# A change to a kernel

A Trainium2 kernel in raw Bass. Each change is traced through the code before it is run; then its result is given, and at the end why.

## The inputs

The reference program's inputs, by name, type and shape:

~~~text
x: float32 [8, 256, 512]
ctx_2048: float32 [8, 256, 512]
mask_BxS2_ff1: float32 [8, 256]
L0_xattn_Wq: float32 [512, 512]
L0_xattn_bq: float32 [512]
L0_xattn_Wk: float32 [512, 512]
L0_xattn_bk: float32 [512]
L0_xattn_Wv: float32 [512, 512]
L0_xattn_bv: float32 [512]
L0_xattn_Wqf: float32 [64, 32]
L0_xattn_Wkf: float32 [64, 32]
L0_xattn_Wo: float32 [512, 512]
L0_xattn_bo: float32 [512]
L0_ffn_w_gate: float32 [2048, 512]
L0_ffn_w_up: float32 [2048, 512]
L0_ffn_w_down: float32 [512, 2048]
L0_ffn_subln_weight: float32 [2048]
~~~

## The kernel

This version passes the check below. Parts that the changes do not touch are left out, as marked.

~~~python
from contextlib import ExitStack
from itertools import groupby
import numpy as np
import concourse.bass as bass
from concourse import mybir
from concourse.alu_op_type import AluOpType as ALU
ACT = mybir.ActivationFunctionType
F32 = mybir.dt.float32
F32R = mybir.dt.float32r
BF16 = mybir.dt.bfloat16
AX_X = mybir.AxisListType.X
P = 128
NB = 8
T = 256
H = 512
KC = H // P
NP = 8
FI = 2048
HF = FI // 2
VW = 66
VP = 68
NT = NB * T // P
WARM = 13
TERNARY_AFTER = ((2, "kv"), (3, "values"), (5, "values"))
Y_ON_DVE = tuple(range(32))
YK_ON_DVE = (30,)
YB_ON_ACT = (27, 28, 29, 31)
HIGH_BANKS = (27, 29, 31)
HALVED = (14, 15)
TAIL = "D9 G12.0:a Q0123 K MG12.0:b,G12.1,D10 S0 S1 G13.0 G13.1 G14.0 G14.1 G15.0 G15.1 B012345 D11 D12 D13 D14 D15"
MAGIC = 12582912.0
COST = {
    "pe": {"kT#.#.#.#": 0.1135, "v#.#.#.#": 0.2285, "kf#.#.#": 0.118, "kv#.#.#.#": 0.06, "qT#.#.#.#": 0.117, "qf#.#.#.#": 0.118,
           "pr#.#.#": 0.229, "at#.#.#": 0.0475, "G#.#": 0.2157, "G#.#.#.#": 0.2157, "U#.#": 0.2157, "U#.#.#.#": 0.2157, "D#.#": 0.2157,
           "oT#.#": 0.109, "xT#.#": 0.109},
    "act": {
        "R#": 0.91, "RR#": 0.96, "Wk.hi#": 0.54, "Wo.hi#": 0.96, "Wq.hi#": 0.96, "Wv.hi#": 0.54, "ctx#.hi#": 0.95, "feat.hi": 0.43,
        "fpad.hi": 0.33, "kT#.#.hi": 0.36, "kv#.#": 0.2, "kvh#.even": 0.33, "kvh#.odd": 0.34, "oT#.hi": 0.49,
        "qT#.#.copy": 0.36, "qT#.#.hi": 0.36, "qf#.#.hi": 0.48, "w#.#.abs": 1.91, "w#.#.fma": 1.99, "xT#.hi": 0.48, "xq#.m": 0.71,
        "yk#": 1.15, "zz#": 1.05,
    },
    "dve": {
        "Wk.lo#": 0.61, "Wo.lo#": 1.16, "Wq.lo#": 1.14, "Wv.lo#": 0.67, "Y#": 1.13, "Z#": 1.14, "am#": 0.6, "ctx#.lo#": 1.13,
        "dn#.#": 0.08, "feat.lo": 0.36, "fpad.lo": 0.34, "kT#.#.lo": 0.39, "kf#.#.rows": 0.67, "kvl#.even": 0.34, "kvl#.odd": 0.34,
        "ln#.#.agg": 0.09, "ln#.#.bst": 0.6, "oT#.lo": 0.6, "on#.#": 0.34, "qT#.#.lo": 0.39, "qf#.#.lo": 0.6, "rd#.#": 0.11, "sx#": 0.12,
        "sy#": 0.08, "v#.#.rows": 0.61, "w#.#.min": 1.14, "w#.#.tern": 0.6, "w#.mean": 0.06, "w#.scale": 0.14, "w#.sum": 0.07, "x#.#": 0.6,
        "xT#.lo": 0.6, "xm#": 0.46, "xn#": 0.46, "xq#.b": 0.33, "y#": 0.66, "y#.#": 0.39, "yb#": 0.6, "yk#": 0.72, "ym#": 1.13,
        "zeros": 0.24,
    },
    "pool": {
        "CW": 0.25, "Y#": 2.33, "c#": 0.22, "cc#": 0.1, "cm#": 0.03, "crs#": 0.18, "kk#": 0.1, "kvh#": 1.5, "kvl#": 1.52,
        "ln#.#.rstd": 0.53, "ln#.#.var": 0.1, "mx#": 0.29, "ones": 0.09, "rs#": 0.47, "so#": 0.16, "ss#": 0.11, "sx#": 0.25, "sxi#": 0.2,
        "syi#": 0.22, "ve#": 0.17, "xbo#": 1.44,
    },
}
LAND = {"xqT#": 2.5, "yqT#": 4.3, "yqT#.#": 3.2}
SLACK = 0.1
URGENT = {}
HOLDS = ("Y", "xbo", "kvh", "kvl")
HELD = ("kk", "kvl", "xn", "xm", "yb", "yk")
def kind(name):
    return "".join("#" if d else "".join(g) for d, g in groupby(name, str.isdigit))
class Plan:
    def __init__(self):
        self.steps = []
        self.index = {}
    def add(self, lane, name, cost, waits, fn, dma=None):
        waits = [w for w in waits if w]
        assert name not in self.index, name
        self.index[name] = len(self.steps)
        self.steps.append((lane, name, cost, waits, fn, dma))
        return name
# ... lines 73 to 78 left out
        for i, (lane, _, _, waits, _, _) in enumerate(self.steps):
# ... lines 80 to 95 left out
        before = list(missing)
# ... lines 97 to 157 left out
        at = {}
# ... lines 159 to 195 left out
        def sync(e):
            run("sp", e)
            e.wait_ge(dma_sems["out"], issued["out"])
        block.sync(sync)
def xattn_bitffn_kernel(nc, x_d, ctx_d, wk_d, wv_d, wq_d, wo_d, feat_d, small_d, bv_d, bo_d, g_d, wg_d, wu_d, wd_d, out_d):
    pl = Plan()
    add = pl.add
    dma_names = ["xqT0", "xqT1", "xqT2", "yqT0", "yqT1", "yqT2", "yqT3"] + [f"yqH{i}.{hh}" for i in HALVED for hh in range(2)]
    with ExitStack() as es:
        def sb(name, shape, dt):
            return es.enter_context(nc.sbuf_tensor(name, shape, dt))
        ps = es.enter_context(nc.psum_tensor("ps", [P, 8, 512], F32))
        small = sb("small", [P, 152], F32)
        eye, bq, bk, mask = small[:, 0:128], small[:, 128:132], small[:, 132:136], small[:, 136:152]
        kvc = sb("kvc", [P, NB, NP, 33], F32)
        cm = sb("cm", [P, 4], F32)
        wsum = sb("wsum", [P, 12], F32)
        wst = sb("wst", [P, 16], F32)
        st = sb("st", [P, 2, NT, 6], F32)
        mv = sb("mv", [P, 2, NT, 2], F32)
        lnv = sb("lnv", [P, 2, NT], F32)
        rstd = sb("rstd", [P, 2, NT], F32)
        tk = sb("tk", [P, 18, NT], F32)
        dn = sb("dn", [P, 2, 16], F32)
        rd = sb("rd", [P, 2, 16], F32)
        AM, SXI, SX, SX3, CC, C2, S0, S1, SS, VE, RS, CRS, M0, M1, MX, SYI, SO, KK = range(18)
        sy = sb("sy", [P, NT], F32)
        es.enter_context(nc.sbuf_tensor("pad352", [P, 88], F32, side="right"))
        fth = es.enter_context(nc.sbuf_tensor("fth", [P, 384], F32R, side="right"))
        ftl = es.enter_context(nc.sbuf_tensor("ftl", [P, 512], F32R, side="right"))
        with ExitStack() as queries:
            wqh = queries.enter_context(nc.sbuf_tensor("wqh", [P, KC, H], F32R, side="right"))
            wql = queries.enter_context(nc.sbuf_tensor("wql", [P, KC, H], F32R, side="right"))
        yqTq = es.enter_context(nc.sbuf_tensor("yqTq", [P, 16, P], BF16, side="right"))
        es.enter_context(nc.sbuf_tensor("kept", [P, 3072], F32, side="right"))
        woh = sb("woh", [P, KC, H], F32R)
        wol = sb("wol", [P, KC, H], F32R)
        qoh = sb("qoh", [P, 1024], F32R)
        qol = sb("qol", [P, 1024], F32R)
        tern = [sb(n, [P, 4 * FI], BF16) for n in ("tg", "tu", "td")]
        g_b = sb("g_b", [P, FI], F32)
        bo_b = sb("bo_b", [P, H], F32)
        xs = sb("xs", [P, NT, H], F32)
        xn = sb("xn", [P, 2, H], F32)
        top = es.enter_context(ExitStack())
        aph = top.enter_context(nc.sbuf_tensor("aph", [P, 2048], F32R))
        apl = top.enter_context(nc.sbuf_tensor("apl", [P, 2048], F32R))
        with ExitStack() as early:
            def sbk(name, shape, dt):
                return early.enter_context(nc.sbuf_tensor(name, shape, dt))
# ... lines 246 to 248 left out
            wkl = sbk("wkl", [P, KC, H], F32R)
            kp = sbk("kp", [P, 2, 1024], F32)
            vt = sbk("vt", [P, 4, NP, VP], F32)
            fpd = sbk("fpd", [P, 256], F32R)
            bv_b = bo_b
            fraw = kp[:, 0, 0:640]
        def sbt(name, shape, dt):
            return top.enter_context(nc.sbuf_tensor(name, shape, dt))
        kvh = sbt("kvh", [P, NP, VW], F32R)
        kvl = sbt("kvl", [P, NP, VW], F32R)
        qy = sbt("qy", [P, 1024], F32R)
        rb = sbt("rb", [P, HF], F32)
        zb = sbt("zb", [P, 3, HF], F32)
# ... lines 262 to 270 left out
        LATE = NT - 3
# ... lines 272 to 274 left out
        def zbuf(u):
            z = zuser[u]
            before = [w for w in range(u) if zuser[w] == z]
            return zbe[:, :] if z == 3 else zb[:, z, :], before[-1] if before else None
        def yqT(i):
            return yqTq[:, :, :] if i == NT - 1 else yqTe[:, i - LATE, :, :] if i in (LATE, LATE + 1) else yqT2[:, i % 2, :, :]
        def f32(ap):
            return ap.bitcast(F32)
        def dma(name, mb, waits, out, in_, sem):
            if sem not in dma_names:
                dma_names.append(sem)
            return add("sp", name, 2.9 * mb, waits, lambda e: e.dma_start(out, in_), sem)
        def mm(name, cost, waits, out, lhsT, rhs, start, stop):
            return add("pe", name, cost, waits, lambda e: e.matmul(out, lhsT, rhs, start=start, stop=stop))
        def act(name, cost, waits, out, in_, func, **kw):
            return add("act", name, cost, waits, lambda e: e.activation(out, in_, func, **kw))
        def tt(lane, name, cost, waits, out, a, b, op):
            return add(lane, name, cost, waits, lambda e: e.tensor_tensor(out, a, b, op))
        def ts(lane, name, cost, waits, out, a, s1, s2, op0, op1):
            return add(lane, name, cost, waits, lambda e: e.tensor_scalar(out, a, s1, s2, op0, op1))
        def stt(name, cost, waits, out, a, s, b, op0, op1):
            return add("dve", name, cost, waits, lambda e: e.scalar_tensor_tensor(out, a, s, b, op0, op1))
        def recip(name, cost, waits, out, a):
            return add("dve", name, cost, waits, lambda e: e.reciprocal(out, a))
        def products(tag, cost, waits, out, left, right, first=True, last=True):
            (lh, ll), (rh, rl) = left, right
            mm(tag + ".0", cost, waits, out, lh, rh, first, False)
            mm(tag + ".1", cost, [], out, lh, rl, False, False)
            return mm(tag + ".2", cost, [], out, ll, rh, False, last)
# ... lines 304 to 308 left out
        slot_user = [[], [], [], []]
        def load_slot(name, s, src):
            return dma(name, 1.0, slot_user[s], slot[s], src, f"slot{s}")
        def split(tag, s, n, hi, lo, loads, war=()):
            w = FI // n
            slot_user[s] = []
            for h in range(n):
                c = slice(w * h, w * h + w)
                waits = [loads[h % len(loads)], *war]
                hh = act(f"{tag}.hi{h}", 0.06 + w * 8.7e-4, waits, hi[:, c], slot[s][:, c], ACT.Copy)
                slot_user[s].append(tt("dve", f"{tag}.lo{h}", 0.07 + w * 1.04e-3, [hh] + waits, lo[:, c], slot[s][:, c], f32(hi[:, c]), ALU.subtract))
            return slot_user[s]
        def flat(t):
            return t[:, :, :].rearrange("p a b -> p (a b)")
        bank_user = {b: [] for b in range(8)}
        listed = []
        turn = [0]
        end1 = "at1.7.2"
        def ctx_load(b, n=1):
            w = KC * T // n
            for h in range(n):
                c = slice(w * h, w * h + w)
                dma(f"ctx{b}.in{h}", 0.5 / n, ctx_lo[b - 2] if b > 1 else [], craw[:, b % 2, c], ctx_d[b][:, c], f"ctx{b % 2}.{h}")
        def ctx_split(b, n=1):
            war = [f"v{b - 2}.1.3.2"] if b > 1 else []
            w = KC * T // n
            ctx_lo[b] = []
            for h in range(n):
                o = slice(w * h, w * h + w)
                c = slice(1024 * (b % 2) + w * h, 1024 * (b % 2) + w * h + w)
                act(f"ctx{b}.hi{h}", 0.06 + w * 8.7e-4, [f"ctx{b}.in{h}"] + war, aph[:, c], craw[:, b % 2, o], ACT.Copy)
                ctx_lo[b].append(tt("dve", f"ctx{b}.lo{h}", 0.07 + w * 1.04e-3, [f"ctx{b}.in{h}", f"ctx{b}.hi{h}"] + war, apl[:, c], craw[:, b % 2, o], f32(aph[:, c]), ALU.subtract))
        ctx_lo = {}
        cw = [slice(H * c, H * c + H) for c in range(KC)]
        def load_piece(c):
            dma(f"Wk.in{c}", 0.25, [], slot[0][:, cw[c]], wk_d[:, cw[c]], f"Wk{c}")
        def load_values(c):
            dma(f"Wv.in{c}", 0.25, [], slot[1][:, cw[c]], wv_d[:, cw[c]], f"Wv{c}")
        ctx_load(0, 4)
        for c in range(KC):
            load_piece(c)
        dma("small", 0.1, [], small[:, :], small_d, "small")
        dma("feat", 0.25, [], fraw, feat_d, "feat")
        for c in range(KC):
            load_values(c)
        dma("bv", 0.25, [], bv_b[:, :], bv_d, "bv")
        ctx_load(1)
        load_slot("Wq", 2, wq_d)
        ctx_split(0, 4)
        Wk_lo = split("Wk", 0, KC, flat(wkh), flat(wkl), [f"Wk.in{c}" for c in range(KC)])
        act("feat.hi", 0.52, ["feat"], fth[:, :], fraw[:, 0:384], ACT.Copy)
        act("fpad.hi", 0.4, ["feat"], fpd[:, :], fraw[:, 384:640], ACT.Copy)
        tt("dve", "fpad.lo", 0.4, ["fpad.hi"], ftl[:, 256:512], fraw[:, 384:640], f32(fpd[:, :]), ALU.subtract)
        tt("dve", "feat.lo", 0.4, ["feat.hi"], ftl[:, 0:256], fraw[:, 0:256], f32(fth[:, 0:256]), ALU.subtract)
        Wv_lo = split("Wv", 1, KC, flat(woh), flat(wol), [f"Wv.in{c}" for c in range(KC)])
        Wq_lo = split("Wq", 2, 2, flat(wqh), flat(wql), ["Wq"])
        dma("g", 1.0, [], g_b[:, :], g_d, "g")
        raw_d = [wg_d, wu_d, wd_d]
        chunk_slot = [3, 0, 1, 2]
        def ternary_load(w):
            for c in range(4):
                s = chunk_slot[c]
                ld = load_slot(f"w{w}.{c}", s, raw_d[w][:, c * 2048:c * 2048 + 2048])
                act(f"w{w}.{c}.abs", 1.85, [ld], tern[w][:, c * 2048:c * 2048 + 2048], slot[s], ACT.Abs, accum_out=wsum[:, 4 * w + c:4 * w + c + 1])
        def ternary(w):
            q = 4 * w
            add("dve", f"w{w}.sum", 0.07, [f"w{w}.{c}.abs" for c in range(4)],
                lambda e: e.tensor_reduce(wst[:, q:q + 1], wsum[:, q:q + 4], AX_X, ALU.add))
            total = ps[:, 6, 511:512]
            mm(f"w{w}.all", 0.25, [f"w{w}.sum", "ones"] + bank_user[6], total, wst[:, q:q + 1].broadcast_to((P, P)), vt[:, 0, 0, 32:33], True, True)
            bank_user[6] = [ts("dve", f"w{w}.mean", 0.1, [f"w{w}.all"], wst[:, q + 2:q + 3], total, 1.0 / (FI * H), 1e-5, ALU.mult, ALU.max)]
            recip(f"w{w}.scale", 0.07, [f"w{w}.mean"], wst[:, q + 3:q + 4], wst[:, q + 2:q + 3])
            for c in range(4):
                s = chunk_slot[c]
                t = tern[w][:, c * 2048:c * 2048 + 2048]
                act(f"w{w}.{c}.fma", 1.95, [f"w{w}.scale", f"w{w}.{c}.abs", "cm0"], slot[s], slot[s], ACT.Identity, scale=wst[:, q + 3:q + 4], bias=cm[:, 0:1])
                ts("dve", f"w{w}.{c}.min", 1.13, [f"w{w}.{c}.fma"], t, slot[s], MAGIC, 1.0, ALU.subtract, ALU.min)
                slot_user[s] = [f"w{w}.{c}.min"]
                add("dve", f"w{w}.{c}.tern", 0.6, [f"w{w}.{c}.min"], lambda e, t=t: e.tensor_scalar(t, t, -1.0, None, ALU.max))
        def means(b, stage):
            if (b, stage) in TERNARY_AFTER:
                w = TERNARY_AFTER.index((b, stage))
                ternary(w)
                if w < 2:
                    ternary_load(w + 1)
        Mg, Mu, Md = wst[:, 2:3], wst[:, 6:7], wst[:, 10:11]
        CW = wst[:, 12:13]
        def biased(tag, oqs, outs, k, bias, copy=None):
            for oq, src in zip(oqs, outs):
                act(f"{tag}.{oq}.hi", 0.4, [k, "small"], qoh[:, T * oq:T * oq + T], src, ACT.Identity, bias=bias[:, oq:oq + 1])
                if copy is not None:
                    act(f"{tag}.{oq}.copy", 0.4, [k, "small"], copy[:, T * oq:T * oq + T], src, ACT.Identity, bias=bias[:, oq:oq + 1])
            los = []
            copies = [f"{tag}.{oq}.copy" for oq in oqs] if copy is not None else []
            for oq, src in zip(oqs, outs):
                qs = slice(T * oq, T * oq + T)
                los.append(stt(f"{tag}.{oq}.lo", 0.4, [f"{tag}.{oqs[-1]}.hi", f"{tag}.{oq}.hi", k, "small"] + copies, qol[:, qs], src, bias[:, oq:oq + 1], f32(qoh[:, qs]), ALU.add, ALU.subtract))
            return los
        def keys(b):
            c0 = 1024 * (b % 2)
            first = b == 0
            banks = (0, 1, 2, 3) if first else (2, 2, 3, 3) if b % 2 else (0, 0, 1, 1)
            order = [(oq, kc) for kc in range(1, KC) for oq in range(4)] if first else [(oq, kc) for oq in range(4) for kc in range(KC)]
            outs = [ps[:, banks[oq], 256 * (0 if first else oq % 2):256 * (0 if first else oq % 2) + 256] for oq in range(4)]
            if first:
                for z, waits in enumerate((["ctx0.hi0", "Wk.hi0"], [ctx_lo[0][0]], [Wk_lo[0]])):
                    for oq in range(4):
                        ws = slice(P * oq, P * oq + P)
                        left, right = (wkl if z == 2 else wkh)[:, 0, ws], (apl if z == 1 else aph)[:, c0:c0 + T]
                        mm(f"kT0.{oq}.0.{z}", 0.12, waits if oq == 0 else [], outs[oq], left, right, z == 0, False)
            for oq, kc in order:
                waits = [ctx_lo[b][kc * len(ctx_lo[b]) // KC], Wk_lo[kc]]
                if kc == 0 and oq % 2 == 0:
                    waits += bank_user[banks[oq]]
                ws = slice(P * oq, P * oq + P)
                cs = slice(c0 + T * kc, c0 + T * kc + T)
                k = products(f"kT{b}.{oq}.{kc}", 0.12, waits, outs[oq], (wkh[:, kc, ws], wkl[:, kc, ws]), (aph[:, cs], apl[:, cs]), kc == 0, kc == KC - 1)
                if kc == KC - 1 and (first or oq % 2):
                    oqs = (oq,) if first else (oq - 1, oq)
                    bank_user[banks[oq]] = biased(f"kT{b}", oqs, [outs[z] for z in oqs], k, bk)
        def values(b, t):
            c0 = 1024 * (b % 2)
            out = ps[:, 4 + t, :]
            calls = []
            for kc in range(KC):
                cs = slice(c0 + T * kc + P * t, c0 + T * kc + P * t + P)
                for z in range(3):
                    def call(kc=kc, cs=cs, z=z):
                        waits = [Wv_lo[kc]] + ctx_lo[b] + (bank_user[4 + t] if kc == z == 0 else [])
                        left, right = apl if z == 2 else aph, wol if z == 1 else woh
                        last = kc == KC - 1 and z == 2
                        k = mm(f"v{b}.{t}.{kc}.{z}", 0.23, waits, out, left[:, cs], right[:, kc, :], kc == z == 0, last)
                        if last:
                            dst = vt[:, (2 * b + t) % 4, :, :].rearrange("p a (c d) -> p a c d", c=2)[:, :, :, 0:32]
                            src = out.rearrange("p (a c d) -> p a c d", a=NP, c=2)
                            bvv = bv_b[:, :].rearrange("p (a c d) -> p a c d", a=NP, c=2)
                            bank_user[4 + t] = [tt("dve", f"v{b}.{t}.rows", 0.62, [k, "bv", "ones"], dst, src, bvv, ALU.add)]
                    calls.append(call)
            return calls
        def features(b):
            for t in range(2):
                for hf in range(2):
                    bank = (2 - 2 * t if b % 2 == 0 else 2 * t) + hf
                    for q in (2 * hf, 2 * hf + 1):
                        out = ps[:, bank, 256 * (q % 2):256 * (q % 2) + 256]
                        i = 2 * b + t
                        waits = [f"kT{b}.{q}.lo", "feat.lo"] + (bank_user[bank] if q % 2 == 0 else [])
                        qs = slice(T * q + P * t, T * q + P * t + P)
                        k = products(f"kf{i}.{q}", 0.118, waits, out, (qoh[:, qs], qol[:, qs]), (fth[:, 0:256], ftl[:, 0:256]))
                    bank_user[bank] = [ts("dve", f"kf{i}.{hf}.rows", 0.66, [k, "small", "fpad.lo"], kp[:, t, 512 * hf:512 * hf + 512], ps[:, bank, :], 0.0, mask[:, i:i + 1], ALU.max, ALU.mult)]
        def kv(b):
            calls = []
            for half in range(2):
                for pr in range(4 * half, 4 * half + 4):
                    for t in range(2):
                        for hd in range(2):
                            def call(half=half, pr=pr, t=t, hd=hd):
                                i = 2 * b + t
                                waits = [f"kf{i}.{half}.rows", f"v{b}.{t}.rows"] + (bank_user[6 + half] if pr % 4 == t == hd == 0 else [])
                                rows = slice(64 * hd, 64 * hd + 64)
                                out = ps[rows, 6 + half, 33 * (pr % 4):33 * (pr % 4) + 33]
                                left, right = kp[:, t, P * pr + 64 * hd:P * pr + 64 * hd + 64], vt[:, i % 4, pr, 33 * hd:33 * hd + 33]
                                k = add("pe", f"kv{b}.{pr}.{t}.{hd}", 0.06, waits, lambda e: e.matmul(out, left, right, start=t == 0, stop=t == 1, tile_position=(0, 64 * hd)))
                                if pr % 4 == 3 and t == hd == 1:
                                    src = ps[:, 6 + half, 0:132].rearrange("p (c d) -> p c d", c=4)
                                    bank_user[6 + half] = [act(f"kv{b}.{half}", 0.3, [f"kv{b}.{pr}.{t}.0", k], kvc[:, b, 4 * half:4 * half + 4, :], src, ACT.Copy)]
                            calls.append(call)
            return calls
        def bank():
            if listed:
                return listed.pop(0)
            turn[0] += 1
            return 4 + (turn[0] - 1) % 4
        def ln_stats(w, i, ready):
            add("dve", f"ln{w}.{i}.bst", 0.61, ready, lambda e: e.bn_stats(st[:, w, i, :], xs[:, i, :]))
            add("dve", f"ln{w}.{i}.agg", 0.08, [f"ln{w}.{i}.bst"], lambda e: e.bn_aggr(mv[:, w, i, :], st[:, w, i, :]))
            ts("pool", f"ln{w}.{i}.var", 0.25, [f"ln{w}.{i}.agg"], lnv[:, w, i:i + 1], mv[:, w, i, 1:2], 1.0, 1e-5, ALU.mult, ALU.add)
            return tt("pool", f"ln{w}.{i}.rstd", 0.47, [f"ln{w}.{i}.var", "cm1"], rstd[:, w, i:i + 1], lnv[:, w, i:i + 1], cm[:, 1:2], ALU.pow)
        def ln1(a):
            for t in range(2):
                i = 2 * a + t
                r = ln_stats(0, i, [f"x{a}"])
                war = [f"oT{i - 2}.3"] if a else [f"warm{WARM - 1}"]
                ts("dve", f"xn{i}", 0.34, [r, f"ln0.{i}.agg"] + war, xn[:, t, :], xs[:, i, :], mv[:, 0, i, 0:1], rstd[:, 0, i:i + 1], ALU.subtract, ALU.mult)
        def transposes(tag, t, waits):
            b = bank()
            for kc in range(KC):
                out, src = ps[:, b, P * kc:P * kc + P], xn[:, t, P * kc:P * kc + P]
                add("pe", f"{tag}.{kc}", 0.11, (waits + bank_user[b] + ["small"]) if kc == 0 else [], lambda e, out=out, src=src: e.transpose(out, src, eye))
            return b, f"{tag}.3"
        def s1(a, t):
            i = 2 * a + t
            b, k = transposes(f"xT{i}", t, [f"xn{i}"])
            src = ps[:, b, :].rearrange("p (a c) -> p a c", a=KC)
            def cols(z):
                return z[:, 0:1024].rearrange("p (a c) -> p a c", a=KC)[:, :, P * t:P * t + P]
            act(f"xT{i}.hi", 0.5, [k], cols(aph), src, ACT.Copy)
            bank_user[b] = [tt("dve", f"xT{i}.lo", 0.62, [k, f"xT{i}.hi"], cols(apl), src, f32(cols(aph)), ALU.subtract)]
        def s2(a, halves=range(2)):
            for o2 in halves:
                b = bank()
                for oq in (2 * o2, 2 * o2 + 1):
                    out = ps[:, b, 256 * (oq % 2):256 * (oq % 2) + 256]
                    ws = slice(P * oq, P * oq + P)
                    for kc in range(KC):
                        waits = []
                        if kc == 0:
                            waits = Wq_lo + [f"xT{2 * a}.lo", f"xT{2 * a + 1}.lo"] + (bank_user[b] if oq % 2 == 0 else [])
                        cs = slice(T * kc, T * kc + T)
                        k = products(f"qT{a}.{oq}.{kc}", 0.1077, waits, out, (wqh[:, kc, ws], wql[:, kc, ws]), (aph[:, cs], apl[:, cs]), kc == 0, kc == KC - 1)
                bank_user[b] = biased(f"qT{a}", (2 * o2, 2 * o2 + 1), [ps[:, b, 0:256], ps[:, b, 256:512]], k, bq, qy if a > 1 else None)
                if a > 1:
                    qs = slice(512 * o2, 512 * o2 + 512)
                    dma(f"qx{a}.{o2}", 0.125, bank_user[b], f32(qoh[64:128, qs]), f32(qol[0:64, qs]), f"qx{o2}")
                    dma(f"qy{a}.{o2}", 0.125, bank_user[b], f32(qy[0:64, qs]), f32(qol[64:128, qs]), f"qy{o2}")
        def features_of(a):
            return (flat(wkh), flat(wkl)) if a == 0 else (aph[:, :], apl[:, :])
        def s3(a, quads=range(4)):
            fh, fl = features_of(a)
            for q in quads:
                b = bank()
                for hf in range(2):
                    out = ps[:, b, 256 * hf:256 * hf + 256]
                    one = slice(P * hf, P * hf + P)
                    qs = slice(T * q, T * q + T)
                    war = bank_user[b] if hf == 0 else []
                    if a < 2:
                        k = products(f"qf{a}.{q}.{hf}", 0.1077, [f"qT{a}.{q}.lo"] + war, out, (fpd[:, one], ftl[:, 256 + P * hf:384 + P * hf]), (qoh[:, qs], qol[:, qs]))
                    else:
                        both = qy if hf else qoh
                        mm(f"qf{a}.{q}.{hf}.0", 0.1077, [f"qx{a}.{q // 2}", f"qy{a}.{q // 2}"] + war, out, fth[:, 256:384], both[:, qs], True, False)
                        k = mm(f"qf{a}.{q}.{hf}.1", 0.1077, [], out, ftl[:, 256 + P * hf:384 + P * hf], both[:, qs], False, True)
                cs = slice(512 * q, 512 * q + 512)
                act(f"qf{a}.{q}.hi", 0.5, [k], fh[:, cs], ps[:, b, :], ACT.Relu)
                bank_user[b] = [stt(f"qf{a}.{q}.lo", 0.62, [k, f"qf{a}.{q}.hi"], fl[:, cs], ps[:, b, :], 0.0, f32(fh[:, cs]), ALU.max, ALU.subtract)]
        def kv_blocks(a):
            war = [f"at{2 * a - 1}.7.2"] if a else []
            for nm, r, c in (("even", 0, 0), ("odd", 64, 33)):
                src = kvc[r:r + 64, a, :, :]
                hi, lo = kvh[r:r + 64, :, c:c + 33], kvl[r:r + 64, :, c:c + 33]
                act(f"kvh{a}.{nm}", 0.4, [f"kv{a}.0", f"kv{a}.1", "kvh0"] + war, hi, src, ACT.Copy)
                tt("dve", f"kvl{a}.{nm}", 0.35, [f"kvh{a}.{nm}", "kvl0"] + war, lo, src, f32(hi), ALU.subtract)
        def s4(a, t, cost=0.032):
            i = 2 * a + t
            calls = []
            for half in range(2):
                def first(half=half):
                    return bank()
                cell = {}
                for p4 in range(4):
                    pr = 4 * half + p4
                    cs = slice(T * pr + P * t, T * pr + P * t + P)
                    for z in range(3):
                        def call(half=half, pr=pr, p4=p4, z=z, cs=cs, cell=cell):
                            waits = []
                            if p4 == 0 and z == 0:
                                cell["b"] = bank()
                                waits = bank_user[cell["b"]] + [f"kvl{a}.even", f"kvl{a}.odd"]
                            if z == 0 and pr % 2 == 0:
                                waits = waits + [f"qf{a}.{pr // 2}.lo"]
                            b = cell["b"]
                            out = ps[:, b, VP * p4:VP * p4 + VW]
                            left = features_of(a)[z == 2]
                            right = kvl if z == 1 else kvh
                            mm(f"at{i}.{pr}.{z}", cost, waits, out, left[:, cs], right[:, pr, :], z == 0, z == 2)
                            if p4 == 3 and z == 2:
                                rows(half, b, f"at{i}.{pr}.{z}")
                        calls.append(call)
            def rows(half, b, k):
                src = ps[:, b, 0:4 * VP].rearrange("p (c d) -> p c d", c=4)
                d = slice(8 * half, 8 * half + 8)
                den = dn[:, t, d].rearrange("p (c d) -> p c d", c=4)
                add("dve", f"dn{i}.{half}", 0.08, [k], lambda e: e.tensor_scalar(den, src[:, :, 32:34], 1e-8, None, ALU.add))
                recip(f"rd{i}.{half}", 0.12, [f"dn{i}.{half}"], rd[:, t, d], dn[:, t, d])
                dst = xn[:, t, 256 * half:256 * half + 256].rearrange("p (c d e) -> p c d e", c=4, d=2)
                num = src.rearrange("p c (d e) -> p c d e", d=2)[:, :, :, 0:32]
                sc = rd[:, t, d].rearrange("p (c d) -> p c d", c=4).unsqueeze(3).broadcast_to((P, 4, 2, 32))
                bank_user[b] = [tt("dve", f"on{i}.{half}", 0.35, [k, f"rd{i}.{half}"], dst, num, sc, ALU.mult)]
            return calls
        def s5(a, t):
            i = 2 * a + t
            tt("pool", f"xbo{i}", 1.23, [f"xn{i}", "bo"], xs[:, i, :], xs[:, i, :], bo_b[:, :], ALU.add)
            b, k = transposes(f"oT{i}", t, [f"on{i}.0", f"on{i}.1"])
            cs = slice(512 * t, 512 * t + 512)
            act(f"oT{i}.hi", 0.5, [k], qoh[:, cs], ps[:, b, :], ACT.Copy)
            bank_user[b] = [tt("dve", f"oT{i}.lo", 0.62, [k, f"oT{i}.hi"], qol[:, cs], ps[:, b, :], f32(qoh[:, cs]), ALU.subtract)]
        def col(k, i):
            return tk[:, k, i:i + 1]
        def s6(a, t):
            i = 2 * a + t
            b = bank()
            for kc in range(KC):
                cs = slice(512 * t + P * kc, 512 * t + P * kc + P)
                waits = [f"oT{i}.lo"] + Wo_lo + bank_user[b] if kc == 0 else []
                k = products(f"pr{i}.{kc}", 0.2138, waits, ps[:, b, :], (qoh[:, cs], qol[:, cs]), (woh[:, kc, :], wol[:, kc, :]), kc == 0, kc == KC - 1)
            bank_user[b] = [tt("dve", f"x1.{i}", 0.62, [k, f"xbo{i}"], xs[:, i, :], ps[:, b, :], xs[:, i, :], ALU.add)]
            r = ln_stats(1, i, [f"x1.{i}"])
# ... lines 606 to 618 left out
        def gate_up(i, h):
            calls = []
            base = 4 if 2 * i + h in HIGH_BANKS else 0
            for w, nm, b0 in ((0, "G", base), (1, "U", base + 2)):
                for kc in range(KC):
                    for n in range(2):
                        def call(w=w, nm=nm, b0=b0, kc=kc, n=n):
                            waits = []
                            if kc == 0 and n == 0:
                                waits = bank_user[b0] + bank_user[b0 + 1] + [f"xqT{i}"] + [f"w{w}.{c}.tern" for c in range(4)]
                            o = FI * kc + HF * h + 512 * n
                            last = kc == KC - 1 and n == 1
                            name = f"{nm}{i}.{h}" if last else f"{nm}{i}.{h}.{kc}.{n}"
                            mm(name, 0.2138, waits, ps[:, b0 + n, :], xqT[:, i % 3, kc, :], tern[w][:, o:o + 512], kc == 0, kc == KC - 1)
                            if last:
                                gate_rows() if nm == "G" else up_rows()
# ... lines 635 to 640 left out
            def gate_rows():
                g = ps[:, base:base + 2, :].rearrange("p a b -> p (a b)")
                act(f"R{u}", 0.95, [f"G{i}.{h}", r_war], r_[:, :], g, ACT.Relu)
                bank_user[base] = bank_user[base + 1] = [f"R{u}"]
                act(f"RR{u}", 0.97, [f"R{u}"], r_[:, :], r_[:, :], ACT.Square)
            def up_rows():
                war = [f"yb{z_before}"] if z_before is not None else [end1, f"at{NT - 1}.7.2"] if u == 27 else [end1]
                bank_user[base + 2] = bank_user[base + 3] = [tt("dve", f"Z{u}", 1.15, [f"U{i}.{h}", f"RR{u}"] + war, zs, ps[:, base + 2:base + 4, :].rearrange("p a b -> p (a b)"), r_[:, :], ALU.mult)]
                quick = u in Y_ON_DVE
                act(f"zz{u}", 1.07, [f"Z{u}"], r_[:, :], zs, ACT.Square, accum_out=col(S0 + h, i))
                tt("dve" if quick else "pool", f"Y{u}", 1.15 if quick else 2.3, [f"Z{u}", f"zz{u}", "g"], zs, zs, g_b[:, HF * h:HF * h + HF], ALU.mult)
                add("dve", f"ym{u}", 1.15, [f"Y{u}"], lambda e: e.tensor_reduce(col(M0 + h, i), zs, AX_X, ALU.max, apply_absolute_value=True))
                if h:
                    quantize()
# ... lines 655 to 686 left out
        def down(i):
# ... lines 688 to 691 left out
            for j, c in [(j, c) for js in (range(0, 8), range(8, 16)) for c in range(n) for j in js]:
                def call(j=j, c=c):
                    waits = []
                    if j == 0:
                        cell[c] = bank()
                        waits = [f"yqT{i}.0" if i in HALVED else f"yqT{i}"] + [f"w2.{z}.tern" for z in range(4)] + bank_user[cell[c]]
                    if j == 8 and i in HALVED:
                        waits = [f"yqT{i}.1"]
                    b = cell[c]
                    k = mm(f"D{i}.{j}" if c == n - 1 else f"D{i}.{j}.{c}", 0.2138 / n, waits, ps[:, b, 0:w], yqT(i)[:, j, :], tern[2][:, 512 * j + w * c:512 * j + w * c + w], j == 0, j == 15)
                    if j == 15:
                        cs = slice(w * c, w * c + w)
                        tag = f"{i}" if n == 1 else f"{i}.{c}"
                        bank_user[b] = [stt(f"y{tag}", 0.7 / n, [k, f"so{i}", f"ln1.{i}.bst", f"xm{i}"], xs[:, i, cs], ps[:, b, 0:w], col(SO, i), xs[:, i, cs], ALU.mult, ALU.add)]
                        dma(f"out{tag}", 0.25 / n, [f"y{tag}"], out_d[i // 2, :, i % 2, cs], xs[:, i, cs], "out")
                calls.append(call)
            return calls
        def mix(main, side, lag=0, end=0):
            side = list(side)
            left, room = len(side), len(main) - lag - end
            for n, call in enumerate(main):
                call()
                k = n - lag + 1
                while side and k > 0 and left - len(side) < (left * k + room - 1) // room:
                    side.pop(0)()
            for call in side:
                call()
# ... lines 719 to 722 left out
        ternary_load(0)
        last = NB - 1
        for b in range(NB):
            keys(b)
            if b == last:
                break
            if b:
                mix(kv(b - 1), [])
            means(b, "kv")
            if b >= 1:
                ctx_load(b + 1)
# ... lines 734 to 740 left out
            if b == 5:
                ts("pool", "CW", 0.3, ["w0.mean", "w1.mean"], CW, Mg, Mg, Mu, ALU.mult, ALU.mult)
                load_slot("Wo", 3, wo_d)
                for n in range(6):
                    dma(f"x{n}", 0.5, slot_user[n // 2], xs[:, 2 * n:2 * n + 2, :], x_d[n], f"x{n}")
            if b == 5:
                ln1(0)
        add("pool", "kvh0", 0.5, ctx_lo[last], lambda e: e.memset(f32(kvh[:, :, :]), 0.0))
        add("pool", "kvl0", 0.5, ctx_lo[last], lambda e: e.memset(f32(kvl[:, :, :]), 0.0))
        listed += [4, 5, 0, 1]
        mix(kv(last - 1), [])
        s1(0, 0)
        s1(0, 1)
        kv_blocks(0)
        features(last)
        s2(0)
        listed += [2, 3, 0, 1]
        s3(0, (0, 1))
        main = values(last, 0) + values(last, 1)
        mix(main[:6], [])
        s3(0, (2, 3))
        listed += [2, 3, 0, 1]
        mix(main[6:], s4(0, 0, 0.1) + s4(0, 1, 0.1), 4)
        left = kv(last)
        mix(left[:16], [])
        dma("bo", 0.25, [f"v{last}.0.rows", f"v{last}.1.rows"], bo_b[:, :], bo_d, "bo")
        Wo_lo = split("Wo", 3, 2, flat(woh), flat(wol), ["Wo"], [f"v{last}.1.3.2"])
        for n in range(6, NB):
            dma(f"x{n}", 0.5, slot_user[n // 2], xs[:, 2 * n:2 * n + 2, :], x_d[n], f"x{n}")
        listed += [4, 5, 6, 7, 4, 5, 6, 7]
        s5(0, 0)
        s5(0, 1)
        mix(left[16:], [])
        ln1(1)
        s6(0, 0)
# ... lines 776 to 779 left out
        kv_blocks(1)
        for p in range(NB - 2):
            a, n = p + 1, p + 2
            early = (0, 1) if p == 0 else ()
# ... lines 784 to 786 left out
            if p:
                kv_blocks(a)
            side = s4(a, 0) + s4(a, 1)
            side.insert(36, lambda: s5(a, 0))
            main = gate_up(2 * p, 1) + (down(2 * p - 1) if 0 < p < NB - 3 else []) + gate_up(2 * p + 1, 0) + gate_up(2 * p + 1, 1)
# ... lines 792 to 803 left out
        def part(word):
            word, _, z = word.partition(":")
            if z != "b":
                rest[word] = gate_up(int(word[1:3]), int(word[4])) if word[0] == "G" else down(int(word[1:]))
            return rest[word][:8] if z == "a" else rest[word][8:] if z == "b" else rest[word]
# ... lines 809 to 825 left out
        sems = {lane: es.enter_context(nc.semaphore(f"s_{lane}")) for lane in ("pe", "act", "dve", "pool", "sp")}
        dma_sems = {n: es.enter_context(nc.semaphore(f"q_{n}")) for n in dma_names}
        with nc.Block() as block:
            pl.emit(nc, block, sems, dma_sems)
_INS = ["x", "ctx", "wk", "wv", "wq", "wo", "feat", "small", "bv", "bo", "g", "wg", "wu", "wd"]
def kernel(**inputs):
# ... lines 832 to 835 left out
    a = {k: _np.asarray(v) for k, v in inputs.items()}
    def rows(w, k):
        return w.T.reshape(k, P, -1).transpose(1, 0, 2).reshape(P, -1)
    def wide(v):
        return _np.broadcast_to(v, (P, v.size))
    def cols(v):
        return v.reshape(-1, P).T
    feat = _np.zeros((P, 640), _np.float32)
# ... lines 844 to 847 left out
    small = _np.concatenate([_np.eye(P, dtype=_np.float32), cols(a["L0_xattn_bq"]), cols(a["L0_xattn_bk"]), cols(a["mask_BxS2_ff1"].reshape(-1))], 1)
# ... lines 849 to 859 left out
    for name in _INS:
        v = _np.ascontiguousarray(laid[name])
        arrays[f"in_{name}_dram"] = v
        args.append(nc.dram_tensor(f"in_{name}_dram", v.shape, _mybir.dt.from_np(v.dtype), kind="ExternalInput").ap())
    args.append(nc.dram_tensor("out_0_dram", (NB, P, 2, H), _mybir.dt.float32, kind="ExternalOutput").ap())
# ... lines 865 to 868 left out
~~~

## The check

Each version is built for the chip and then run in the instruction-level simulator with its race detector on. The run must end, and the outputs must be finite and agree with the reference within bounds. A version can fail by a data race, a semaphore race, a deadlock, NaN or inf, wrong values, a read of memory that it has not written, or a refusal by the build. The simulator fills memory that was never written with NaN and refuses most reads of bytes that still belong to an earlier tile. The race detector takes semaphore waits and drains, with what follows from them, as order. Queue order serves between TensorE's matmuls and transposes, except in the row-tile case below; on another engine it does not order a compute instruction's write after an earlier compute instruction's read, whatever the distance. It also counts as data races, when nothing orders them, two engines on one PSUM bank and 32-partition quadrant, reads included; two matmuls from different row tiles of one tiling mode into one bank and quadrant; and two Pool instructions in which different Q7 cores both read or both write the same 16 partitions, the cores being counted from each operand's start partition. A wait on an engine's compute instruction covers its earlier compute instructions. Most reads of SBUF or PSUM bytes last written under another tensor's name are refused, padding included.

## Change 1, to the kernel above

~~~diff
--- before.py
+++ after.py
@@ -30,18 +30,18 @@
 TAIL = "D9 G12.0:a Q0123 K MG12.0:b,G12.1,D10 S0 S1 G13.0 G13.1 G14.0 G14.1 G15.0 G15.1 B012345 D11 D12 D13 D14 D15"
 MAGIC = 12582912.0
 COST = {
-    "pe": {"kT#.#.#.#": 0.1135, "v#.#.#.#": 0.2285, "kf#.#.#": 0.118, "kv#.#.#.#": 0.06, "qT#.#.#.#": 0.117, "qf#.#.#.#": 0.118,
+    "pe": {"kT#.#.#.#": 0.1135, "v#.#.#.#": 0.2285, "kf#.#.#.#": 0.015, "kv#.#.#.#": 0.06, "qT#.#.#.#": 0.117, "qf#.#.#.#": 0.118,
            "pr#.#.#": 0.229, "at#.#.#": 0.0475, "G#.#": 0.2157, "G#.#.#.#": 0.2157, "U#.#": 0.2157, "U#.#.#.#": 0.2157, "D#.#": 0.2157,
            "oT#.#": 0.109, "xT#.#": 0.109},
     "act": {
         "R#": 0.91, "RR#": 0.96, "Wk.hi#": 0.54, "Wo.hi#": 0.96, "Wq.hi#": 0.96, "Wv.hi#": 0.54, "ctx#.hi#": 0.95, "feat.hi": 0.43,
-        "fpad.hi": 0.33, "kT#.#.hi": 0.36, "kv#.#": 0.2, "kvh#.even": 0.33, "kvh#.odd": 0.34, "oT#.hi": 0.49,
+        "fpad.hi": 0.33, "kT#.#.all": 0.36, "feat.raw": 0.33, "kv#.#": 0.2, "kvh#.even": 0.33, "kvh#.odd": 0.34, "oT#.hi": 0.49,
         "qT#.#.copy": 0.36, "qT#.#.hi": 0.36, "qf#.#.hi": 0.48, "w#.#.abs": 1.91, "w#.#.fma": 1.99, "xT#.hi": 0.48, "xq#.m": 0.71,
         "yk#": 1.15, "zz#": 1.05,
     },
     "dve": {
         "Wk.lo#": 0.61, "Wo.lo#": 1.16, "Wq.lo#": 1.14, "Wv.lo#": 0.67, "Y#": 1.13, "Z#": 1.14, "am#": 0.6, "ctx#.lo#": 1.13,
-        "dn#.#": 0.08, "feat.lo": 0.36, "fpad.lo": 0.34, "kT#.#.lo": 0.39, "kf#.#.rows": 0.67, "kvl#.even": 0.34, "kvl#.odd": 0.34,
+        "dn#.#": 0.08, "fpad.lo": 0.34, "kf#.#.rows": 0.39, "kvl#.even": 0.34, "kvl#.odd": 0.34,
         "ln#.#.agg": 0.09, "ln#.#.bst": 0.6, "oT#.lo": 0.6, "on#.#": 0.34, "qT#.#.lo": 0.39, "qf#.#.lo": 0.6, "rd#.#": 0.11, "sx#": 0.12,
         "sy#": 0.08, "v#.#.rows": 0.61, "w#.#.min": 1.14, "w#.#.tern": 0.6, "w#.mean": 0.06, "w#.scale": 0.14, "w#.sum": 0.07, "x#.#": 0.6,
         "xT#.lo": 0.6, "xm#": 0.46, "xn#": 0.46, "xq#.b": 0.33, "y#": 0.66, "y#.#": 0.39, "yb#": 0.6, "yk#": 0.72, "ym#": 1.13,
@@ -221,7 +221,8 @@
         AM, SXI, SX, SX3, CC, C2, S0, S1, SS, VE, RS, CRS, M0, M1, MX, SYI, SO, KK = range(18)
         sy = sb("sy", [P, NT], F32)
         es.enter_context(nc.sbuf_tensor("pad352", [P, 88], F32, side="right"))
-        fth = es.enter_context(nc.sbuf_tensor("fth", [P, 384], F32R, side="right"))
+        fkr = es.enter_context(nc.sbuf_tensor("fkr", [P, 256], F32, side="right"))
+        fth = es.enter_context(nc.sbuf_tensor("fth", [P, 128], F32R, side="right"))
         ftl = es.enter_context(nc.sbuf_tensor("ftl", [P, 512], F32R, side="right"))
         with ExitStack() as queries:
             wqh = queries.enter_context(nc.sbuf_tensor("wqh", [P, KC, H], F32R, side="right"))
@@ -230,6 +231,8 @@
         es.enter_context(nc.sbuf_tensor("kept", [P, 3072], F32, side="right"))
         woh = sb("woh", [P, KC, H], F32R)
         wol = sb("wol", [P, KC, H], F32R)
+        with ExitStack() as keys_place:
+            kT = keys_place.enter_context(nc.sbuf_tensor("kT", [P, 1024], F32))
         qoh = sb("qoh", [P, 1024], F32R)
         qol = sb("qol", [P, 1024], F32R)
         tern = [sb(n, [P, 4 * FI], BF16) for n in ("tg", "tu", "td")]
@@ -356,10 +359,10 @@
         load_slot("Wq", 2, wq_d)
         ctx_split(0, 4)
         Wk_lo = split("Wk", 0, KC, flat(wkh), flat(wkl), [f"Wk.in{c}" for c in range(KC)])
-        act("feat.hi", 0.52, ["feat"], fth[:, :], fraw[:, 0:384], ACT.Copy)
+        act("feat.raw", 0.43, ["feat"], fkr[:, :], fraw[:, 0:256], ACT.Copy)
+        act("feat.hi", 0.3, ["feat"], fth[:, :], fraw[:, 256:384], ACT.Copy)
         act("fpad.hi", 0.4, ["feat"], fpd[:, :], fraw[:, 384:640], ACT.Copy)
         tt("dve", "fpad.lo", 0.4, ["fpad.hi"], ftl[:, 256:512], fraw[:, 384:640], f32(fpd[:, :]), ALU.subtract)
-        tt("dve", "feat.lo", 0.4, ["feat.hi"], ftl[:, 0:256], fraw[:, 0:256], f32(fth[:, 0:256]), ALU.subtract)
         Wv_lo = split("Wv", 1, KC, flat(woh), flat(wol), [f"Wv.in{c}" for c in range(KC)])
         Wq_lo = split("Wq", 2, 2, flat(wqh), flat(wql), ["Wq"])
         dma("g", 1.0, [], g_b[:, :], g_d, "g")
@@ -370,13 +373,13 @@
                 s = chunk_slot[c]
                 ld = load_slot(f"w{w}.{c}", s, raw_d[w][:, c * 2048:c * 2048 + 2048])
                 act(f"w{w}.{c}.abs", 1.85, [ld], tern[w][:, c * 2048:c * 2048 + 2048], slot[s], ACT.Abs, accum_out=wsum[:, 4 * w + c:4 * w + c + 1])
-        def ternary(w):
+        def ternary(w, b):
             q = 4 * w
             add("dve", f"w{w}.sum", 0.07, [f"w{w}.{c}.abs" for c in range(4)],
                 lambda e: e.tensor_reduce(wst[:, q:q + 1], wsum[:, q:q + 4], AX_X, ALU.add))
-            total = ps[:, 6, 511:512]
-            mm(f"w{w}.all", 0.25, [f"w{w}.sum", "ones"] + bank_user[6], total, wst[:, q:q + 1].broadcast_to((P, P)), vt[:, 0, 0, 32:33], True, True)
-            bank_user[6] = [ts("dve", f"w{w}.mean", 0.1, [f"w{w}.all"], wst[:, q + 2:q + 3], total, 1.0 / (FI * H), 1e-5, ALU.mult, ALU.max)]
+            total = ps[:, b, 511:512]
+            mm(f"w{w}.all", 0.25, [f"w{w}.sum", "ones"] + bank_user[b], total, wst[:, q:q + 1].broadcast_to((P, P)), vt[:, 0, 0, 32:33], True, True)
+            bank_user[b] = [ts("dve", f"w{w}.mean", 0.1, [f"w{w}.all"], wst[:, q + 2:q + 3], total, 1.0 / (FI * H), 1e-5, ALU.mult, ALU.max)]
             recip(f"w{w}.scale", 0.07, [f"w{w}.mean"], wst[:, q + 3:q + 4], wst[:, q + 2:q + 3])
             for c in range(4):
                 s = chunk_slot[c]
@@ -388,7 +391,7 @@
         def means(b, stage):
             if (b, stage) in TERNARY_AFTER:
                 w = TERNARY_AFTER.index((b, stage))
-                ternary(w)
+                ternary(w, 2 if stage == "kv" else 6)
                 if w < 2:
                     ternary_load(w + 1)
         Mg, Mu, Md = wst[:, 2:3], wst[:, 6:7], wst[:, 10:11]
@@ -407,7 +410,7 @@
         def keys(b):
             c0 = 1024 * (b % 2)
             first = b == 0
-            banks = (0, 1, 2, 3) if first else (2, 2, 3, 3) if b % 2 else (0, 0, 1, 1)
+            banks = (0, 1, 2, 3) if first else (6, 6, 7, 7)
             order = [(oq, kc) for kc in range(1, KC) for oq in range(4)] if first else [(oq, kc) for oq in range(4) for kc in range(KC)]
             outs = [ps[:, banks[oq], 256 * (0 if first else oq % 2):256 * (0 if first else oq % 2) + 256] for oq in range(4)]
             if first:
@@ -425,7 +428,7 @@
                 k = products(f"kT{b}.{oq}.{kc}", 0.12, waits, outs[oq], (wkh[:, kc, ws], wkl[:, kc, ws]), (aph[:, cs], apl[:, cs]), kc == 0, kc == KC - 1)
                 if kc == KC - 1 and (first or oq % 2):
                     oqs = (oq,) if first else (oq - 1, oq)
-                    bank_user[banks[oq]] = biased(f"kT{b}", oqs, [outs[z] for z in oqs], k, bk)
+                    bank_user[banks[oq]] = [act(f"kT{b}.{z}.all", 0.4, [k, "small"], kT[:, T * z:T * z + T], outs[z], ACT.Identity, bias=bk[:, z:z + 1]) for z in oqs]
         def values(b, t):
             c0 = 1024 * (b % 2)
             out = ps[:, 4 + t, :]
@@ -447,31 +450,38 @@
             return calls
         def features(b):
             for t in range(2):
-                for hf in range(2):
-                    bank = (2 - 2 * t if b % 2 == 0 else 2 * t) + hf
-                    for q in (2 * hf, 2 * hf + 1):
-                        out = ps[:, bank, 256 * (q % 2):256 * (q % 2) + 256]
-                        i = 2 * b + t
-                        waits = [f"kT{b}.{q}.lo", "feat.lo"] + (bank_user[bank] if q % 2 == 0 else [])
-                        qs = slice(T * q + P * t, T * q + P * t + P)
-                        k = products(f"kf{i}.{q}", 0.118, waits, out, (qoh[:, qs], qol[:, qs]), (fth[:, 0:256], ftl[:, 0:256]))
-                    bank_user[bank] = [ts("dve", f"kf{i}.{hf}.rows", 0.66, [k, "small", "fpad.lo"], kp[:, t, 512 * hf:512 * hf + 512], ps[:, bank, :], 0.0, mask[:, i:i + 1], ALU.max, ALU.mult)]
+                i = 2 * b + t
+                for q in range(4):
+                    for r in range(4):
+                        for c in range(2):
+                            waits = [f"kT{b}.{q}.all", "feat.raw"] + (bank_user[r] if t == q == c == 0 else [])
+                            o = T * q + P * t + 64 * c
+                            left, right = kT[32 * r:32 * r + 32, o:o + 64], fkr[32 * r:32 * r + 32, 64 * r:64 * r + 64]
+                            out = ps[64 * c:64 * c + 64, r, 256 * t + 64 * q:256 * t + 64 * q + 64]
+                            add("pe", f"kf{i}.{q}.{r}.{c}", 0.015, waits, lambda e, out=out, left=left, right=right, at=(32 * r, 64 * c): e.matmul(out, left, right, start=True, stop=True, tile_position=at))
+                for r in range(4):
+                    dst = kp[:, t, :].rearrange("p (q r f) -> p r q f", q=4, r=4)[:, r]
+                    src = ps[:, r, 256 * t:256 * t + 256].rearrange("p (q f) -> p q f", q=4)
+                    ready = [f"kf{i}.3.{r}.0", f"kf{i}.3.{r}.1", "small", "feat.raw", "feat.hi", "fpad.lo"]
+                    rows = [ts("dve", f"kf{i}.{r}.rows", 0.4, ready, dst, src, 0.0, mask[:, i:i + 1], ALU.max, ALU.mult)]
+                    bank_user[r] = bank_user[r] + rows if t else rows
         def kv(b):
             calls = []
+            base = 6 if b == NB - 1 else 0
             for half in range(2):
                 for pr in range(4 * half, 4 * half + 4):
                     for t in range(2):
                         for hd in range(2):
                             def call(half=half, pr=pr, t=t, hd=hd):
                                 i = 2 * b + t
-                                waits = [f"kf{i}.{half}.rows", f"v{b}.{t}.rows"] + (bank_user[6 + half] if pr % 4 == t == hd == 0 else [])
+                                waits = [f"kf{i}.{r}.rows" for r in range(4)] + [f"v{b}.{t}.rows"] + (bank_user[base + half] if pr % 4 == t == hd == 0 else [])
                                 rows = slice(64 * hd, 64 * hd + 64)
-                                out = ps[rows, 6 + half, 33 * (pr % 4):33 * (pr % 4) + 33]
+                                out = ps[rows, base + half, 33 * (pr % 4):33 * (pr % 4) + 33]
                                 left, right = kp[:, t, P * pr + 64 * hd:P * pr + 64 * hd + 64], vt[:, i % 4, pr, 33 * hd:33 * hd + 33]
                                 k = add("pe", f"kv{b}.{pr}.{t}.{hd}", 0.06, waits, lambda e: e.matmul(out, left, right, start=t == 0, stop=t == 1, tile_position=(0, 64 * hd)))
                                 if pr % 4 == 3 and t == hd == 1:
-                                    src = ps[:, 6 + half, 0:132].rearrange("p (c d) -> p c d", c=4)
-                                    bank_user[6 + half] = [act(f"kv{b}.{half}", 0.3, [f"kv{b}.{pr}.{t}.0", k], kvc[:, b, 4 * half:4 * half + 4, :], src, ACT.Copy)]
+                                    src = ps[:, base + half, 0:132].rearrange("p (c d) -> p c d", c=4)
+                                    bank_user[base + half] = [act(f"kv{b}.{half}", 0.3, [f"kv{b}.{pr}.{t}.0", k], kvc[:, b, 4 * half:4 * half + 4, :], src, ACT.Copy)]
                             calls.append(call)
             return calls
         def bank():
@@ -536,7 +546,7 @@
                         k = products(f"qf{a}.{q}.{hf}", 0.1077, [f"qT{a}.{q}.lo"] + war, out, (fpd[:, one], ftl[:, 256 + P * hf:384 + P * hf]), (qoh[:, qs], qol[:, qs]))
                     else:
                         both = qy if hf else qoh
-                        mm(f"qf{a}.{q}.{hf}.0", 0.1077, [f"qx{a}.{q // 2}", f"qy{a}.{q // 2}"] + war, out, fth[:, 256:384], both[:, qs], True, False)
+                        mm(f"qf{a}.{q}.{hf}.0", 0.1077, [f"qx{a}.{q // 2}", f"qy{a}.{q // 2}"] + war, out, fth[:, :], both[:, qs], True, False)
                         k = mm(f"qf{a}.{q}.{hf}.1", 0.1077, [], out, ftl[:, 256 + P * hf:384 + P * hf], both[:, qs], False, True)
                 cs = slice(512 * q, 512 * q + 512)
                 act(f"qf{a}.{q}.hi", 0.5, [k], fh[:, cs], ps[:, b, :], ACT.Relu)
@@ -747,19 +757,19 @@
                 ln1(0)
         add("pool", "kvh0", 0.5, ctx_lo[last], lambda e: e.memset(f32(kvh[:, :, :]), 0.0))
         add("pool", "kvl0", 0.5, ctx_lo[last], lambda e: e.memset(f32(kvl[:, :, :]), 0.0))
-        listed += [4, 5, 0, 1]
+        listed += [4, 5, 6, 7]
         mix(kv(last - 1), [])
         s1(0, 0)
         s1(0, 1)
         kv_blocks(0)
         features(last)
         s2(0)
-        listed += [2, 3, 0, 1]
+        listed += [0, 1, 2, 3]
         s3(0, (0, 1))
         main = values(last, 0) + values(last, 1)
         mix(main[:6], [])
         s3(0, (2, 3))
-        listed += [2, 3, 0, 1]
+        listed += [0, 1, 2, 3]
         mix(main[6:], s4(0, 0, 0.1) + s4(0, 1, 0.1), 4)
         left = kv(last)
         mix(left[:16], [])
~~~

### Trace

1. The hunks, in order.
 - `COST`: names change (`kf#.#.#.#`, `kT#.#.all`, `feat.raw`); times only.
 - Allocation: `fth` shrinks from 384 to 128 columns and `fkr` [P, 256] F32 is new, both on the right side.
 - `kT` [P, 1024] F32 is allocated in a scope that closes before `qoh`.
 - Loads: `feat.raw` fills `fkr`, `feat.hi` fills the small `fth`, and `feat.lo` goes.
 - `ternary(w, b)` takes a bank; `means` passes 2 for stage "kv" and 6 otherwise.
 - `keys`: banks (6, 6, 7, 7) after the first block; one ACT write to `kT` replaces hi, lo.
 - `features`: 32-row tiles, bank `r`, columns `256 * t + 64 * q`, and four `rows` reads per t.
 - `kv`: banks 0 and 1, but 6 and 7 for the last block.
 - `s3` reads `fth[:, :]`; the `listed` bank orders change.

2. Space. The right side holds 256 + 128 columns in place of 384, which is the same byte count. `kT` is 4096 bytes and its scope closes before `qoh`, also 4096 bytes, so the left side does not grow. This closes.

3. Does `kT` sharing bytes with `qoh` cause a stale read or an unordered write? The last readers of `kT` are the `kf14` and `kf15` matmuls of `features(last)`. `s2(0)` follows, and `qT0.0.hi` writes `qoh` after waiting on `k`, a PE matmul queued after every kf. The Trainium skill's TensorE page states that MATMULs complete in program order, so that wait covers the kf reads. `s3(0)` reads `qoh` only after `qT0.q.lo`, which waits on the hi writes under the name `qoh`. The remaining suspicion is `kT` rewritten by `keys(b)`: `kT{b}.{z}.all` waits on a key matmul, which the PE takes after the previous block's features. Closed, subject to lines 734 to 740, which are left out.

4. Who writes `fkr` and `fth` before the first read? `feat.raw` copies `fraw[:, 0:256]` and each kf waits on it. `feat.hi` writes all 128 columns of `fth`, from `fraw[:, 256:384]`, the same data that `fth[:, 256:384]` held. `ftl[:, 0:256]` is no longer written, and the printed readers use only columns 256 onward. `fraw` lies in `kp`, so the first `rows` write must follow its readers: `ready` lists "feat.raw", "feat.hi" and "fpad.lo", and `fpad.lo` waits on `fpad.hi`. Closed by those names.

5. Are the values the same? For q=1, r=2 the left operand is partitions 64 to 95 of `kT`, channels 192 to 223, and the right is rows 64 to 95, columns 128 to 191 of `fkr`. The result goes to bank 2, columns `256*t+64`, and then to `kp` at q=1, r=2, position 256+128=384. The old form computed 128 contracted channels by 256 columns for q=1, with column 128 of that quarter at 256+128=384. With a block-diagonal feature matrix the other rows add zero; that matrix is built in lines 844 to 847, left out, and the new slice is consistent with it. F32 operands meet F32 operands. Indices agree.

6. Do different row tiles meet in one bank? Row tile `32 * r` always writes bank `r`: 0, 1, 2, 3. For c=0 and c=1 the output partitions are 0–63 and 64–127, which match the column positions 0 and 64. No two row tiles share a bank. That question ends here.

7. Bank users across blocks. `keys(b)` waits on `bank_user[6]` and `[7]` at kc=0 of each pair and leaves the ACT reads there. `kv(b-1)` in banks 0 and 1 waits on `bank_user`, which holds the rows of both t. The "kv" ternary takes bank 2, waits on its rows, and leaves `w0.mean`. For the last block `s2(0)` takes 6 and 7 after the `kT7` reads, `s3` takes 0 to 3 after the rows, and `kv(7)` takes 6 and 7 after `qT0.*.lo`. Each waits on the previous reader.

8. Inside `features`, which reader precedes each write? Both t use the same bank `r`: t=0 in columns 0 to 255, t=1 in columns 256 to 511. The wait line is `waits = [f"kT{b}.{q}.all", "feat.raw"] + (bank_user[r] if t == q == c == 0 else [])`. Take b=0.
 - t=0, q=0, r=0, c=0: `kf0.0.0.0` waits on `bank_user[0]`, the `kT0.0.all` read. Good.
 - t=0, q=3, r=0, c=1: `kf0.3.0.1` completes bank 0's first half.
 - `kf0.0.rows` on DVE waits on `kf0.3.0.0`, `kf0.3.0.1` and setup names, then reads `ps[:, 0, 0:256]` on all 128 partitions. `bank_user[0]` becomes `["kf0.0.rows"]`.
 - t=1, q=0, r=0, c=0: the condition `t == q == c == 0` is false. `kf1.0.0.0` waits on `kT0.0.all` and `feat.raw` only, both long done, and writes partitions 0–63 of bank 0, columns 256 to 319.

9. Does anything else order `kf1.0.0.0` after `kf0.0.rows`? Its two waits are ACT instructions, and neither follows the rows of this block. `kf0.0.rows` waits on nothing of t=1. PE order puts `kf1.0.0.0` after the t=0 matmuls, but that says nothing about the DVE. The columns are disjoint, yet the Trainium skill's PSUM page states that a collision is per bank and 32-partition quadrant, whichever columns are touched. The same holds for r=1, 2, 3, and for a middle block (b=4: `kf9.0.2.0` against `kf8.2.rows` in bank 2) and the last (`kf15` against `kf14`). The removed code put t=0 and t=1 into different banks and waited on `bank_user[bank]` for each. The scheduler and `run` lines are left out; no printed wait supplies this order.

10. The other direction, `kf1.0.rows` against the next block, is covered by `bank_user[r] + rows`. The kf results are single `start=True` groups, so the bits cleared by t=1 cost no sum.

11. Weighing. Operands, values and buffer reuse all close. The unordered pair in step 8 recurs in every block and bank: PE writes of t=1 against DVE reads of t=0 in bank `r`. It needs no rare schedule, since the detector looks for ordering, and it comes first in `features(0)`. The forecast is a PSUM bank race. The remaining doubt lies in the left-out lines that turn the plan into waits.

Verdict before the run: it fails with a data race (chance of passing: 8 in 100).

### Result

The version failed with a data race.

~~~text
PsumBankConflict: PSUM bank conflict (core 0): DVE READ(ps) and the earlier PE WRITE(ps) both use PSUM bank 0, partitions 0-31, and nothing orders them: the earlier instruction is PE instruction #142 and engine DVE is only synchronized with PE instructions through #111.
Prior Instruction I-208 :  PE Matmult out=[dt.float32@ps_set+448:[[4096, 64], [1, 64]]] in=[dt.float32@fkr_set:[[256, 32], [1, 64]], dt.float32@kT_set+896:[[1024, 32], [1, 64]]] start_tensor_calc=True stop_tensor_calc=True tile_size=(32, 64) tile_position=(0, 0)  update:S[s_pe]++1
Current Instruction I-4489 : DVE TensorScalarPtr wait:S[s_dve]>=15 out=[dt.float32@kp_set:[[2048, 128], [256, 4], [1, 64]]] in=[dt.float32@ps_set:[[4096, 128], [1, 256]], 0, dt.float32@small_set+136:[[152, 128], [1, 1]]] op0=AluOpType.max reverse0=False op1=AluOpType.mult reverse1=False apply_transpose=False is_tensor_scalar_addr=False is_scalar_tensor_tensor=False is_tensor_tensor_scan=False negate_second_output=False  update:S[s_dve]++1
~~~

## Trying a fix

Step 8 found this. Column 448 is 256+64*3, so PE #142 is `kf1.3.0.0`; the DVE read, with mask column 136, is `kf0.0.rows`, synchronized only through #111, `kf0.3.0.1`, 31 matmuls earlier. Each second-half group needs a wait on `bank_user[r]`.

~~~diff
--- before.py
+++ after.py
@@ -455,5 +455,5 @@
                     for r in range(4):
                         for c in range(2):
-                            waits = [f"kT{b}.{q}.all", "feat.raw"] + (bank_user[r] if t == q == c == 0 else [])
+                            waits = [f"kT{b}.{q}.all", "feat.raw"] + (bank_user[r] if q == c == 0 else [])
                             o = T * q + P * t + 64 * c
                             left, right = kT[32 * r:32 * r + 32, o:o + 64], fkr[32 * r:32 * r + 32, 64 * r:64 * r + 64]
~~~

At t=1 `bank_user[r]` holds that bank's t=0 `rows`, so each bank's first t=1 matmul waits for the DVE read, and the PE queue carries the wait to the others. Those rows need only t=0 matmuls, so no cycle of waits appears. No space is added. The remaining risk is a second fault hidden by this early stop, in the bank handover or in left-out scheduling lines; the printed handovers appear ordered. Chance of passing: 85 in 100.

The patched version passed the check.

The run confirms the missing order and ends clean, on no chip. The patch cures the fault: all PE writes of t=1 to a bank now follow its t=0 read. The order could also be put on the side of the reads, with the t=0 `rows` waiting for the t=1 matmuls of their bank. "Those rows need only t=0 matmuls" is false: `ready` also names "small", "feat.raw", "feat.hi" and "fpad.lo", which need no t=1 matmul.

## Why change 1 failed

The rule, from the PSUM page and the check, is by bank and 32-partition quadrant, disjoint columns included. Before the change the two t had different banks, `(2 - 2 * t if b % 2 == 0 else 2 * t) + hf`, each guarded by `bank_user[bank]`. A run on a chip would go wrong when the write and the read overlap: the page measured `PSUM_COLLISION` (1004) and wrong reads.

The trace in hindsight. Steps 8 and 9 decided it, and they hold. Step 8 took the first matmul of the t=1 group and the message another one of the same group; the cause is the same. Step 11's doubt about the left-out lines is settled: the plan's waits supplied no order there. Steps 3 and 5 rested partly on left-out lines (734 to 740, 844 to 847); the patched version keeps those parts and passes, so the check found no fault in them. The trace named no second fault, and none showed.

To carry over. When a change lets two engines use one PSUM bank in the same 32-partition quadrant, as here the matmuls of one loop trip and the reads of another, check that a wait orders the two accesses, one way or the other. Disjoint columns do not keep them apart.
